# A change to a kernel

A Trainium2 kernel in raw Bass. Each change is traced through the code before it is run; then its result is given, and at the end why.

## The inputs

From the reference program:

~~~python
kernel_name = 'mk_perceiver_d2_seqx_r2_e4c3b0'
~~~

The reference program's inputs, by name, type and shape:

~~~text
x: float32 [1, 512, 512]
ctx_1024: float32 [1, 8192, 512]
mask_BxS2_bk0: bool [1, 8192]
mask_Bx1xSxS2_ik1: int32 [1, 1, 512, 8192]
L0_xattn_Wq: float32 [512, 512]
L0_xattn_bq: float32 [512]
L0_xattn_Wkv: float32 [1024, 512]
L0_xattn_bkv: float32 [1024]
L0_xattn_qn_w: float32 [32]
L0_xattn_qn_b: float32 [32]
L0_xattn_kn_w: float32 [32]
L0_xattn_kn_b: float32 [32]
L0_xattn_Wo: float32 [512, 512]
L0_xattn_bo: float32 [512]
L0_attn_w_qkv: float32 [512, 1536]
L0_attn_b_qkv: float32 [1536]
L0_attn_w_out: float32 [512, 512]
L0_attn_b_out: float32 [512]
L0_ffn_router: float32 [512, 8]
L0_ffn_W1: float32 [8, 512, 2048]
L0_ffn_W2: float32 [8, 2048, 512]
L1_xattn_Wq: float32 [512, 512]
L1_xattn_bq: float32 [512]
L1_xattn_Wk: float32 [512, 512]
L1_xattn_bk: float32 [512]
L1_xattn_Wv: float32 [512, 512]
L1_xattn_bv: float32 [512]
L1_xattn_Wo: float32 [512, 512]
L1_xattn_bo: float32 [512]
L1_attn_cantor_coords: float32 [1024]
L1_attn_Wq: float32 [512, 512]
L1_attn_Wk: float32 [512, 512]
L1_attn_Wv: float32 [512, 512]
L1_attn_Wo: float32 [512, 512]
L1_attn_bo: float32 [512]
L1_ffn_Wg: float32 [512, 8]
L1_ffn_W1: float32 [8, 512, 1024]
L1_ffn_W2: float32 [8, 1024, 512]
~~~

## The kernel

This version passes the check below. Parts that the changes do not touch are left out, as marked.

~~~python
from contextlib import ExitStack
import numpy as np
import concourse.bass as bass
from concourse import mybir
F32 = mybir.dt.float32
BF16 = mybir.dt.bfloat16
I32 = mybir.dt.int32
U8 = mybir.dt.uint8
ALU = mybir.AluOpType
ACT = mybir.ActivationFunctionType
AX = mybir.AxisListType
P = 128
D = 512
T = 512
NQ = T // P
DC = D // P
H = 16
HD = D // H
G = P // HD
S2 = 8192
KB = 512
NB = S2 // KB
KT_ = KB // P
E = 8
NR = 15
SCALE = float(HD) ** -0.5
NEG = -1.0e30
LOWEST = -3.0e38
WINDOW = 32
NP = 4
UNSUMMED = 2
BIAS_PARTS = (1, 3)
VEC = ["L0x_bq", "L0x_bk", "L0x_bv", "L0a_bq", "L0a_bk", "L0a_bv", "L1x_bq", "L1x_bk", "L1x_bv", "zero",
       "qn_w", "qn_b", "kn_w", "kn_b"]
C_N0, C_L0, C_N1, C_L1, C_NR, C_E, C_M = 0, 1, 32, 33, 64, 65, 81
def consts():
    p = np.arange(P)
    pick = (p % HD == 3) * 1.0
    rows = np.zeros((P, P))
    rows[:, 0:HD] = P + p[None, :HD]
    rows[:, HD:2 * HD] = p[:, None] % HD == p[None, :HD]
    rows[:, 2 * HD], rows[:, 2 * HD + 1] = p, pick
    rows[:, 2 * HD + 2], rows[:, 2 * HD + 3] = -NEG * pick, np.where(pick > 0, NEG, 1.0)
    at = np.arange(E * (E - 1))
    rows[:, 2 * HD + 4:2 * HD + 4 + E * (E - 1)] = at[None, :] % (E - 1) < at[None, :] // (E - 1)
    c = {"ident": np.eye(P), "group_mean": (p[:, None] // HD == p[None, :] // HD) / HD,
         "before": (p[:, None] < p[None, :]) * 1.0, "upto": (p[:, None] <= p[None, :]) * 1.0,
         "ones": np.ones((P, P)), "ramp": np.tile(p[None, :], (P, 1)) * 1.0,
         "chunk_cols": np.tile(p[None, :] // HD == p[None, :] % HD // (HD // DC), (P, 1)) * 1.0,
# ... lines 50 to 56 stand in the diff
    count = np.zeros((T, T))
    for off in range(-WINDOW, WINDOW):
        np.add.at(count, (i, np.clip(i + off, 0, T - 1)), 1.0)
    window = np.where(count > 0, np.log(np.maximum(count, 1.0)), NEG)
    out = np.zeros((2, 2, P, NQ, T), np.float32)
    for n, b in enumerate((later, window)):
        out[n, 0] = b.reshape(NQ, P, T).transpose(1, 0, 2)
        out[n, 1] = b.T.reshape(NQ, P, T).transpose(1, 0, 2)
    return out
def in_parts(a):
    bf = mybir.dt.np(BF16)
    parts = []
    for _ in range(3):
        parts.append(a.astype(bf))
        a = a - parts[-1].astype(np.float32)
    return np.stack(parts, axis=-3)
class Attention:
    def __init__(self, name, wq, wk, wv, wo, bo, fixed=None, count=None, norm=False, row_mask=False,
                 keys_begun=False, lists=None, first=False, slots=None):
        self.name, self.wq, self.wk, self.wv, self.wo, self.bo = name, wq, wk, wv, wo, bo
        self.fixed = fixed
        self.count = count
        self.norm = norm
        self.row_mask = row_mask
        self.keys_begun = keys_begun
        self.lists = lists
        self.first = first
        self.slots = slots
        self.keys_of, self.queries_of = [(0, KB)] * NQ, [(0, T)] * KT_
        if fixed is not None:
            self.keys_of = [(max(0, P * q - WINDOW) if fixed else P * q, min(KB, P * q + P + WINDOW) if fixed else KB)
                            for q in range(NQ)]
            self.queries_of = [(max(0, P * k - WINDOW) if fixed else 0, min(T, P * k + P + WINDOW) if fixed else P * k + P)
                               for k in range(KT_)]
        self.order = list(range(KT_))[::-1] if fixed == 0 else list(range(KT_))
# ... lines 92 to 105 left out
UNWAITED = []
def wait_alone(eng, sem, value):
    eng.wait_ge(sem, value)
    eng.sem_inc(UNWAITED[0], 1)
def to_raise(m, loops, further={}):
    fresh, m.fresh = m.fresh, []
    if not loops:
        return 0
    m.raises += [(sem, 1 + further.get(sem, 0)) for sem in fresh]
    return 1
def raise_all(nc, m):
    raises, m.raises = m.raises, []
    if not raises:
        return
    for sem, amount in raises:
        nc.gpsimd.sem_inc(sem, amount)
def one(j):
    return slice(j, j + 1) if isinstance(j, int) else bass.ds(j, 1)
def first_iterations(nc, i):
    return nc.s_assert_within(i, 0, NB // 4 - 1, skip_runtime_bounds_check_because="inside If(i < NB // 4)")
def active_loop(eng, n, body, also=None):
    with eng.Fori(0, NB // 4) as group:
        with eng.If(group * 4 < n):
            with eng.Fori(0, 4) as j:
                i = group * 4 + j
                with eng.If(i < n):
                    body(i)
                if also is not None:
                    also(i)
def over_blocks(eng, L, n, body):
    if L.fixed is not None:
        body(0)
        return
    active_loop(eng, n, body)
# ... lines 140 to 158 stand in the diff
            v = nc.vector
            v.memset(m.CTL[:, :], 0).then_inc(steps_done, 1)
            v.memset(m.MINUS1[:, :], -1.0).then_inc(steps_done, 1)
            v.memset(m.ONEB[:, :], 1.0).then_inc(steps_done, 1)
            dve.wait_ge(keys_known, 16)
            v.tensor_reduce(F, m.KM[0:NB, 0:KB], AX.X, ALU.max).then_inc(steps_done, 1)
# ... lines 165 to 177 stand in the diff
            t = nc.tensor
# ... lines 179 to 185 stand in the diff
def unmasked_blocks(nc, m, tag, unmasked, count):
    steps_done, products_done = m.sem(tag + "_dve"), m.sem(tag + "_pe")
    F, POS, LST, RF = m.small[0:NB, 80:81], m.small[0:NB, 82:83], m.small[0:NB, 84:84 + NB], m.small[:, 116:120]
    class Parts:
        listed, listed_at = steps_done, 12
        @staticmethod
        def vector(dve):
            v = nc.vector
            v.tensor_reduce(RF, unmasked, AX.X, ALU.max).then_inc(steps_done, 1)
            dve.wait_ge(steps_done, 1)
            v.tensor_scalar(m.RA[:, :], RF, 0.0, None, ALU.is_gt).then_inc(steps_done, 1)
            v.tensor_scalar(RF, RF, 0.0, None, ALU.is_le).then_inc(steps_done, 1)
            v.tensor_scalar(unmasked, unmasked, 0.0, None, ALU.is_gt).then_inc(steps_done, 1)
            dve.wait_ge(products_done, 1)
            v.tensor_reduce(F, m.bank[0][0:NB, 0:5], AX.X, ALU.add).then_inc(steps_done, 1)
            v.tensor_copy(m.RAROW[:, :], m.bank[1][:, :]).then_inc(steps_done, 1)
            dve.wait_ge(steps_done, 6)
            v.tensor_scalar(m.RN[:, :], m.RA[:, :], NEG, None, ALU.mult).then_inc(steps_done, 1)
            v.tensor_scalar(m.RNROW[:, :], m.RAROW[:, :], NEG, None, ALU.mult).then_inc(steps_done, 1)
            dve.wait_ge(steps_done, 8)
            v.tensor_scalar(F, F, 0.0, None, ALU.is_gt).then_inc(steps_done, 1)
            dve.wait_ge(products_done, 2)
            v.tensor_copy(POS, m.bank[2][0:NB, 0:1]).then_inc(steps_done, 1)
            dve.wait_ge(steps_done, 10)
            v.tensor_scalar(LST, m.ramp[0:NB, 1:NB + 1], POS, F, ALU.is_equal, ALU.mult).then_inc(steps_done, 1)
            dve.wait_ge(products_done, 3)
            v.tensor_copy(m.CTL[0:1, count:count + 1 + NB], m.bank[3][0:1, 0:1 + NB]).then_inc(steps_done, 1)
            dve.wait_ge(steps_done, 12)
        @staticmethod
        def counts(pe):
            t = nc.tensor
            pe.wait_ge(steps_done, 4)
            for q in range(NQ):
                t.matmul(m.bank[0][0:NB, 0:1], unmasked[:, q, :], m.ones[:, 0:1], start=q == 0, stop=q == NQ - 1)
            for q in range(NQ):
                t.matmul(m.bank[0][0:NB, 1 + q:2 + q], m.ones[:, 0:NB], RF[:, q:q + 1], start=False, stop=True,
                         skip_group_check=True)
            for q in range(NQ):
                last = t.matmul(m.bank[1][:, q * P:(q + 1) * P], m.RA[:, q:q + 1].to_broadcast([P, P]), m.ident[:, :],
# ... lines 225 to 227 left out
        def positions(pe):
            t = nc.tensor
            pe.wait_ge(steps_done, 9)
            t.matmul(m.bank[2][0:NB, 0:1], m.upto[0:NB, 0:NB], F, start=True, stop=True).then_inc(products_done, 1)
        @staticmethod
        def blocks(pe):
            t = nc.tensor
            pe.wait_ge(steps_done, 11)
            t.matmul(m.bank[3][0:1, 0:1], m.ones[0:NB, 0:1], F, start=True, stop=True)
            t.matmul(m.bank[3][0:1, 1:1 + NB], m.index[0:NB, 0:1], LST, start=True, stop=True).then_inc(products_done, 1)
    return Parts
def normalised_rows(nc, m, tag):
    steps_done, std_ready, transposed, copied = m.sem(tag + "_ln"), m.sem(tag + "_ln_sqrt"), m.sem(tag + "_ln_tr"), m.sem(tag + "_ln_xnt")
    ST, MV, SD = m.small[:, 0:24], m.small[:, 24:32], m.small[:, 32:36]
    class Parts:
# ... lines 243 to 260 left out
        def vector_copies(dve):
            v = nc.vector
            for c in (0, 2):
                dve.wait_ge(transposed, c + 1)
                v.tensor_copy(m.XNT[:, c, :], m.bank[c][:, :]).then_inc(copied, 1)
# ... lines 266 to 275 left out
        def tensor(pe):
            pe.wait_ge(steps_done, 14)
            for c in range(DC):
                for t in range(NQ):
                    last = nc.tensor.transpose(m.bank[c][:, t * P:(t + 1) * P], m.XN[:, t, c * P:(c + 1) * P], m.ident[:, :])
                last.then_inc(transposed, 1)
    return Parts
def normalised_tiles(nc, m, n, turned):
    steps_done, std_ready, transposed, copied = (m.sem(n + x) for x in ("_ln", "_ln_sqrt", "_ln_tr", "_ln_xnt"))
    ST, MV, SD = m.small[:, 0:24], m.small[:, 24:32], m.small[:, 32:36]
    STEPS = 5
    class Parts:
# ... lines 288 to 313 left out
        def turn(pe, q):
            pe.wait_ge(steps_done, STEPS * q + STEPS)
            for c in range(DC):
                last = nc.tensor.transpose(m.bank[turned[q]][:, c * P:(c + 1) * P], m.XN[:, q, c * P:(c + 1) * P], m.ident[:, :])
# ... lines 318 to 327 left out
def rows(g, n=HD):
    return slice(HD * g, HD * g + n)
def row_maxima(nc, m, L):
    n = L.name + "_max"
    dyn, norm = L.fixed is None, L.norm
    N = normalised_rows(nc, m, n) if dyn and not L.keys_begun else None
    U = unmasked_blocks(nc, m, n + "_blocks", m.UNMASKED[:, :, :], L.lists) if L.lists is not None else None
    S = active_blocks(nc, m, n + "_active", L.count) if L.first else None
# ... lines 336 to 339 left out
    steps_done, centred = m.sem(n + "_dve"), m.sem(n + "_centred", norm)
# ... lines 341 to 400 left out
    class Parts:
        @staticmethod
        def sync(sp):
            if S:
                sp.wait_ge(S.listed, S.listed_at)
# ... lines 406 to 424 left out
            if S:
                S.load_x(sp)
# ... lines 427 to 493 left out
        def tensor(pe):
            if S:
                S.tensor(pe)
# ... lines 497 to 524 left out
            def variances(j):
                pe.wait_ge(k_read, j * NK + DC - 1 + B)
                pe.wait_ge(squared, j * DC + DC + B)
                for c in range(DC):
                    last = t.matmul(m.bank[6][rows(c), :], m.head_cols[:, 0:HD], m.SQ[:, c, :], start=True, stop=True)
# ... lines 530 to 550 left out
            def spread(j, before, half, at):
                pe.wait_ge(inverse_ready, j * INVERTED + INVERTED + B)
                pe.wait_ge(scores_taken, before + at - 2)
                for e in range(2):
                    c = 2 * half + e
                    last = t.matmul(m.pair[at % 3][:, e, :], m.head_rows[rows(c), :], m.RSTD[rows(c), :],
                                    start=True, stop=True)
                last.then_inc(scores_ready, 1)
            def quad(i, at, k):
# ... lines 560 to 564 left out
                for half in range(2):
                    pe.wait_ge(scores_taken, first_pair(i) + max(0, at - 2 + half))
                    for e in range(2):
                        g = 2 * half + e
                        last = t.matmul(m.pair[(at + half) % 3][:, e, k0:k1], QF[rows(g), c, q * P:(q + 1) * P],
                                        m.KF[rows(g), c, k0:k1], start=True, stop=True)
# ... lines 571 to 601 left out
                    for d in range(DC):
                        project_keys(j, x, d)
            def all_queries(c):
                if norm:
                    pe.wait_ge(centred, 3 * c + 3)
                for d in range(DC):
                    project_queries(c, d)
            def query_variances(first):
                pe.wait_ge(q_read, first + 2)
                for c in (first, first + 1):
                    last = t.matmul(m.bank[6 + first // 2][rows(c), :], m.head_cols[:, 0:HD], m.SQ[:, c, :], start=True, stop=True)
                last.then_inc(q_variance, 1)
            def query_spread(first):
                pe.wait_ge(q_inverse, first // 2 + 1)
                for c in (first, first + 1):
                    t.matmul(m.bank[2 + c], m.head_rows[rows(c), :], m.RSTDQ[rows(c), :], start=True, stop=True).then_inc(q_spread, 1)
            if not dyn:
                all_keys(0, [0])
                all_queries(0)
                if U:
                    U.counts(pe)
                    all_keys(0, [1])
                    U.positions(pe)
                    all_queries(1)
                    U.blocks(pe)
                    pe.wait_ge(U.listed, U.listed_at)
                pe.wait_ge(wv_loaded, 16)
                scores(0, False)
                return 1
            if norm:
                pe.wait_ge(S.vectors, 16)
                for j, b in enumerate((L.bq, L.bk)):
                    last = t.matmul(m.bank[5][:, 4 * j:4 * j + 4], m.gmean[:, :], m.vec(b), start=True, stop=True)
                last.then_inc(biases_read, 1)
            if not begun:
# ... lines 637 to 644 stand in the diff
            all_queries(1)
            if norm:
                pe.wait_ge(inverse_ready, INVERTED + B)
                for half in range(2):
                    for e in range(2):
                        c = 2 * half + e
                        last = t.matmul(m.pair[1 + half][:, e, :], m.head_rows[rows(c), :], m.RSTD[rows(c), :], start=True, stop=True)
                    last.then_inc(scores_ready, 1)
                pe.wait_ge(k_read, NK + B)
                query_variances(0)
            all_queries(2)
            if not norm:
                all_queries(3)
            else:
                pe.wait_ge(centred, 3 * DC)
                project_queries(3, 0)
                pe.wait_ge(scores_taken, PRE + B)
                query_spread(0)
                for d in range(1, DC):
                    project_queries(3, d)
                query_variances(2)
                pe.wait_ge(q_scaled, 2)
            if not begun:
                pe.wait_ge(wv_loaded, 16)
            if S:
                pe.wait_ge(S.listed, S.listed_at)
            nb = blocks_to_do(pe, m, L)
            pe.wait_ge(q_read, DC)
            def body(i):
                with pe.If(i + 1 < nb):
                    scores(i, True)
                with pe.If(i + 1 >= nb):
                    if begun:
                        with pe.If(i < 1):
                            pe.wait_ge(context_loaded, 32 + B)
# ... lines 680 to 683 left out
        def scalar(act, at_last):
            if S:
                act.wait_ge(S.listed, S.listed_at)
# ... lines 687 to 693 left out
            def keys(j, c):
                if dyn:
                    act.wait_ge(keys_final, j * DC + B)
                act.wait_ge(k_projected, j * NK + c + 1 + B)
                b = m.vec(L.bk)[:, c:c + 1]
                bank = m.bank[6 + c % 2] if dyn else m.bank[6]
                if norm:
                    a.activation(m.SQ[:, c, :], bank, ACT.Square, bias=b).then_inc(squared, 1)
                a.activation((m.KW if dyn else m.KF)[:, c, :], bank, ACT.Identity, bias=b).then_inc(k_read, 1)
# ... lines 703 to 708 left out
                if free is not None:
                    act.wait_ge(scores_ready, chunk_scored(free, c))
                a.activation(m.KF[:, c, :], m.KW[:, c, :], ACT.Identity, bias=m.vec("kn_b")[:, 0:1],
                             scale=m.vec("kn_w")[:, 0:1]).then_inc(keys_final, 1)
            def values(i, kb):
                if dyn:
                    act.wait_ge(values_stored[kb], i * 16 + 16 + B)
                act.wait_ge(v_projected, i * KT_ + kb + 1 + B)
                a.activation(m.V[:, kb, :], value_bank(kb), ACT.Copy).then_inc(v_read, 1)
            def scaled_query(c):
                act.wait_ge(q_projected, c + 1)
                a.activation(QF[:, c, :], m.bank[7], ACT.Identity, bias=m.vec(L.bq)[:, c:c + 1], scale=SCALE).then_inc(q_read, 1)
            def squared_query(c):
                act.wait_ge(q_projected, c + 1)
                b = m.vec(L.bq)[:, c:c + 1]
                a.activation(m.SQ[:, c, :], m.bank[c % 2], ACT.Square, bias=b).then_inc(q_root, 1)
                a.activation(QF[:, c, :], m.bank[c % 2], ACT.Identity, bias=b).then_inc(q_read, 1)
            def query_roots(first):
                act.wait_ge(q_variance, first // 2 + 1)
                s = slice(HD * first, HD * (first + 2))
                a.activation(m.RSTDQ[s, :], m.bank[6 + first // 2][s, :], ACT.Sqrt, bias=m.EPS[s, :]).then_inc(q_root, 1)
            def finish_query(c):
                act.wait_ge(q_scaled, c + 1)
                a.activation(QF[:, c, :], QF[:, c, :], ACT.Identity, bias=m.vec("qn_b")[:, 0:1],
                             scale=m.vec("qn_w")[:, 0:1]).then_inc(query_ready, 1)
            if not dyn:
                act.wait_ge(steps_done, 2)
                for c in range(DC):
                    keys(0, c)
                    scaled_query(c)
                for kb in range(KT_):
                    values(0, kb)
                return nb
            if not begun:
# ... lines 743 to 752 stand in the diff
                query_roots(0)
                squared_query(2)
                finish_keys(0, 0, None)
                finish_query(0)
                finish_query(1)
                squared_query(3)
                finish_keys(0, 1, None)
                query_roots(2)
                finish_keys(0, 2, None)
                finish_keys(0, 3, None)
                finish_query(2)
                finish_query(3)
            if L.row_mask:
                act.wait_ge(first_bias, NQ)
            def masked(i):
                for q in range(NQ):
                    act.wait_ge(bias_ready, i * NQ + q + 1 + B)
                    a.activation(m.SQ[:, q, :], m.MB[:, q, :], ACT.Copy, accum_out=m.SUMS[:, q, one(i)]).then_inc(mask_summed, 1)
            def body(i):
                if L.row_mask:
                    masked(i)
                def count_one(u):
                    if counting:
                        with act.If(i < NB // 4):
                            count(first_iterations(nc, i), u)
                with act.If(i + 1 < nb):
                    keys(i + 1, 0)
                    keys(i + 1, 1)
                    count_one(0)
                    keys(i + 1, 2)
                    count_one(1)
                    keys(i + 1, 3)
                    if norm:
                        key_roots(i + 1)
# ... lines 787 to 818 left out
        def gpsimd(pool):
# ... lines 820 to 830 left out
            if S:
# ... lines 832 to 842 left out
            for c in range(DC):
                row = c * (HD // DC)
                g.tensor_copy(m.HEADROWS[:, c, :].rearrange("p (g n) -> p g n", n=HD),
                              m.ident.rearrange("p (g n) -> p g n", n=HD)[:, :, row:row + 1].to_broadcast([P, G, HD])
                              ).then_inc(zeroed, 1)
            if S:
                pool.wait_ge(S.listed, S.listed_at)
# ... lines 850 to 882 left out
        def vector(dve, at_last):
            if S:
                S.vector(dve)
# ... lines 886 to 895 left out
            def scale(j, half, before, pair):
                dve.wait_ge(scores_ready, before + 1)
# ... lines 898 to 902 left out
                dve.wait_ge(scores_taken, before + 1)
# ... lines 904 to 947 left out
                        with dve.If(i < 1):
                            scale_query(2)
                            scale_query(3)
                    if ahead and norm and k == MASK_AFTER:
                        key_mask(i + 1)
                    if ahead and norm and k in INVERSE_AFTER:
                        invert(i + 1, INVERSE_AFTER.index(k))
                if whole:
                    dve.wait_ge(scores_taken, first_pair(i) + (NPAIR if ahead else 2 * NS))
                    v.tensor_tensor(m.MX[:, :], m.MX[:, :], m.MXW[:, :], ALU.max).then_inc(maxima_done, 1)
                    wait_alone(dve, maxima_done, i + 1 + B)
            v.memset(m.MX[:, :], LOWEST).then_inc(steps_done, 1)
            if norm:
                v.memset(m.EPS[:, :], 1e-6).then_inc(steps_done, 1)
                dve.wait_ge(S.vectors, 16)
                for b in ("qn_w", "qn_b"):
                    v.tensor_scalar(m.vec(b), m.vec(b), SCALE, None, ALU.mult).then_inc(steps_done, 1)
                dve.wait_ge(biases_read, 1)
                for j, b in enumerate((L.bq, L.bk)):
                    v.tensor_tensor(m.vec(b), m.vec(b), m.bank[5][:, 4 * j:4 * j + 4], ALU.subtract).then_inc(steps_done, 1)
            elif not dyn:
                v.tensor_scalar(m.vec(L.bq), m.vec(L.bq), SCALE, None, ALU.mult).then_inc(steps_done, 1)
            else:
                v.tensor_scalar(m.RAROWS[:, :], m.RAROW[:, :], SCALE, None, ALU.mult).then_inc(steps_done, 1)
            if not dyn:
                dve.wait_ge(steps_done, 2)
                if U:
                    U.vector(dve)
                maxima(0, False)
                dve.wait_ge(scores_taken, 2 * NS)
                return nb
            if not begun:
                dve.wait_ge(S.weights, 16)
                for x in range(DC):
# ... lines 982 to 991 stand in the diff
                    invert(0, part)
                def invert_query(first):
                    dve.wait_ge(q_root, first + 2 + first // 2 + 1)
                    s = m.RSTDQ[HD * first:HD * (first + 2), :]
                    v.reciprocal(s, s).then_inc(q_inverse, 1)
                for half in range(2):
                    scale(0, half, B + half, m.pair[1 + half])
                invert_query(0)
                scale_query(0)
                scale_query(1)
                invert_query(2)
            else:
                dve.wait_ge(steps_done, 2)
                for c in range(DC):
                    dve.wait_ge(q_projected, c + 1)
                    v.scalar_tensor_tensor(QF[:, c, :], m.bank[c % 2], m.vec(L.bq)[:, c:c + 1],
                                           m.RAROWS[:, :], ALU.add, ALU.mult).then_inc(q_read, 1)
                    if c == 1:
                        first_row_bias()
            def body(i):
                if not norm:
                    maxima(i, True)
                    return
                with dve.If(i + 1 < nb):
                    maxima(i, True)
                with dve.If(i + 1 >= nb):
                    maxima(i, False)
                    at_last(dve)
            if L.row_mask:
                dve.wait_ge(first_bias, NQ)
            active_loop(dve, nb, body)
            if not whole:
                wait_alone(dve, scores_taken, first_pair(nb))
            return nb
# ... lines 1026 to 1030 left out
    A.first_loads = S.first_loads if S else None
    return A
def shifts(nc, m, L, A):
    n = L.name
    steps_done, transposed, summed, flags_written = (
        m.sem(n + x, used) for x, used in (("_shift_dve", True), ("_shift_tr", True), ("_shift_sums", L.row_mask), ("_shift_flags", L.row_mask)))
    even_written, odd_written = m.sem(n + "_shift_even"), m.sem(n + "_shift_odd")
    ORDER = (0, 1, 3, 2) if L.fixed is None else (0, 1, 2, 3)
    TURNED = [ORDER.index(c) + 1 for c in range(DC)]
    R = m.small[:, 0:64]
    parts = m.NMX.rearrange("p (a w) -> p a w", w=HD)
    class Parts:
# ... lines 1043 to 1068 left out
        def vector_copies(dve):
            for c in () if L.norm else (0, 2):
                dve.wait_ge(transposed, TURNED[c])
                nc.vector.tensor_copy(m.SHIFT[:, c, :], m.bank[4 + c]).then_inc(even_written, 1)
# ... lines 1073 to 1078 left out
        def tensor(pe, values_read, masks_summed):
            t = nc.tensor
            if L.row_mask:
                pe.wait_ge(steps_done, 1)
                pe.wait_ge(A.mask_summed, masks_summed)
                t.matmul(m.bank[0][0:1, 0:NQ * NB], m.ones[:, 0:1], m.SUMS[:, :, :], start=True, stop=True).then_inc(summed, 1)
            pe.wait_ge(steps_done, 4)
            for c in ORDER:
                if c > 1:
                    pe.wait_ge(A.v_read, values_read - (c != ORDER[-1]))
                for q in range(NQ):
                    at = (q * DC + c) * P
                    last = t.matmul(m.bank[4 + c][:, q * P:(q + 1) * P], m.NMX[:, at:at + P], m.IDB[:, :], start=True, stop=True)
                last.then_inc(transposed, 1)
    return Parts
def routing_of_tiles(nc, m, n, RS, router_loaded, rows_turned):
    logits_done, chosen, ranked, counted = (m.sem(n + x) for x in ("_logits", "_chosen", "_ranked", "_counted"))
    steps_done, hot_ready, first_rows = m.sem(n + "_rt_tiles"), m.sem(n + "_hot"), m.sem(n + "_first_rows")
# ... lines 1097 to 1104 left out
    ramp8 = m.ramp[:, 0:E]
# ... lines 1106 to 1109 left out
    class Parts:
# ... lines 1111 to 1137 left out
        def stay_busy(n, bank):
            for _ in range(n):
                nc.tensor.matmul(bank[:, :], m.ident[:, :], m.CON[:, 0:KB // P, :].rearrange("p k n -> p (k n)"),
                                 start=True, stop=True)
        @staticmethod
        def count(q):
            return nc.tensor.matmul(m.bank[COUNTS][0:E, 0:1], r3(SM)[:, q, :], m.ones[:, 0:1], start=q == 0, stop=q == NQ - 1)
        @staticmethod
        def add_before(k, b):
            tiles = [q for q in GROUPS[k] if q > b]
            out = m.bank[RANKS[k]][:, E * tiles[0]:E * tiles[-1] + E].rearrange("p (t e) -> p t e", e=E)
            return nc.tensor.matmul(out, m.ones[:, :], r3(SM)[:, b:b + 1, :].to_broadcast([P, len(tiles), E]), start=b == 0,
                                    stop=b == tiles[-1] - 1, skip_group_check=True)
        @staticmethod
        def rank_in_tiles(k):
            at = slice(E * GROUPS[k][0], E * GROUPS[k][-1] + E)
            return nc.tensor.matmul(m.bank[RANKS[k]][:, at], m.before[:, :], SM[:, at], start=k == 0, stop=k < 2, skip_group_check=True)
# ... lines 1155 to 1218 left out
def project_out(nc, m, L, router_loaded, weights_loaded):
# ... lines 1220 to 1225 left out
    OUT, TURNED = ((0, 7, 6, 5), (1, 2, 3, 1)) if routed else ((5, 6, 7, 0), SPREAD)
# ... lines 1227 to 1231 left out
    N = normalised_tiles(nc, m, n, TURNED)
    R = routing_of_tiles(nc, m, n, L.slots, router_loaded, N.ready) if routed else None
    biased = L.bv != "zero"
    chunk_final = chunk_ready if biased else normalised
    class Parts:
# ... lines 1237 to 1242 left out
        def sum_columns(pe, sum_taken, sums, added_up, additions, unsummed):
            t = nc.tensor
            for h in range(2):
                if h:
                    pe.wait_ge(added_up, additions - 1)
                def column_sums(c, tile, q0, q1, last):
                    for g in range(G):
                        product = t.matmul(m.bank[DEN[h]][rows(g), q0:q1], m.chunk_cols[:, rows(c)], tile[:, g, q0:q1],
# ... lines 1251 to 1281 left out
        def tensor(pe):
            t = nc.tensor
            def columns_of_two_tiles(bank, W):
                for d in range(DC):
                    t.matmul(bank[:, 0:2 * P], W[:, d, 0:P], m.XNT[:, d, 0:2 * P], start=d == 0, stop=d == DC - 1)
            if routed:
                R.parts.tensor_weights(pe)
            for q in range(NQ):
                if q == 1:
                    Parts.spread_inverses(pe, 1)
                if q:
                    Parts.project(pe, q)
                if routed and q > 1:
                    R.parts.logits(pe, q - 2)
                if routed and q == NQ - 1:
                    R.parts.first_ranks(pe)
                if q:
                    N.turn(pe, q - 1)
            if routed:
                R.parts.stay_busy(2, m.bank[4])
                N.turn(pe, NQ - 1)
                R.parts.logits(pe, NQ - 2)
                R.parts.begin_ranks(pe)
                R.parts.first_hot_rows(pe, 0)
                R.parts.logits(pe, NQ - 1)
                R.parts.second_ranks(pe)
                R.parts.first_hot_rows(pe, 1)
                R.parts.last_ranks(pe)
                return
            pe.wait_ge(weights_loaded, 32)
            pe.wait_ge(N.ready, 2)
            columns_of_two_tiles(m.bank[6], m.WK)
            N.turn(pe, NQ - 1)
            columns_of_two_tiles(m.bank[7], m.WQ)
# ... lines 1316 to 1321 left out
        def scalar(act):
            a = nc.scalar
            a.activation(m.WARM[:, 0:1], m.ones[0:1, 0:1], ACT.Sqrt)
# ... lines 1325 to 1329 left out
            for q in range(NQ):
                N.root(act, q)
                if q:
                    N.copy(act, q - 1)
            N.copy(act, NQ - 1)
            act.wait_ge(N.ready, NQ)
        @staticmethod
        def vector(dve):
# ... lines 1338 to 1345 left out
            for q in range(NQ):
# ... lines 1347 to 1349 left out
                N.vector(dve, q)
# ... lines 1351 to 1359 left out
def weighted_values(nc, m, L, weights, A):
# ... lines 1361 to 1379 left out
    class Parts:
# ... lines 1381 to 1421 left out
        def tensor(pe, nb):
            t = nc.tensor
            def times_values(i, s):
# ... lines 1425 to 1431 left out
                for g in range(G):
                    h = G * c + g
                    last = t.matmul(m.bank[6 + c % 2][rows(g), q0:q1], m.V[:, kt[k], HD * h:HD * h + HD],
# ... lines 1435 to 1437 left out
            def scores(i, s, flag):
# ... lines 1439 to 1454 left out
                for g in range(G if biases else 0):
                    if g % 2 == 0:
                        pe.wait_ge(exp_ready, max(0, 2 * s - 2 + g // 2))
                    for j, (a, b) in enumerate(biases):
                        t.matmul(out(g, a, b), m.IDB[:, :], m.MBF[j][:, kt[k], a:b], start=j == 0, stop=False,
                                 skip_group_check=True)
                def products(begun):
                    for g in range(G):
                        if not begun and g % 2 == 0:
                            pe.wait_ge(exp_ready, i * (2 * NS) + max(0, 2 * s - 2 + g // 2) + B)
                        t.matmul(out(g), m.KF[rows(g), c, ks], m.QF[rows(g), c, q0:q1], start=not begun, stop=False,
# ... lines 1466 to 1468 left out
                else:
                    with pe.If(flag > 0):
                        for g in range(G):
                            if g % 2 == 0:
                                pe.wait_ge(exp_ready, i * (2 * NS) + max(0, 2 * s - 2 + g // 2) + B)
                            t.matmul(out(g), m.IDB[:, :], m.MBK[:, kt[k], q0:q1], start=True, stop=False)
# ... lines 1475 to 1478 left out
                for g in range(G):
                    last = t.matmul(out(g), stationary[rows(g, NROW), :], m.SHIFT[rows(g, NROW), c, q0:q1], start=False, stop=True,
# ... lines 1481 to 1547 left out
        def vector(dve, nb):
# ... lines 1549 to 1596 left out
            M.vector_copies(dve)
# ... lines 1598 to 1650 left out
def mixture(nc, m, tag, w1, w2, F, RS, probs, relu2, A, W, following=None, result=None):
# ... lines 1652 to 1654 left out
    steps_done, products_done, exp_ready = (m.sem(tag + x) for x in ("_rt_dve", "_rt_pe", "_rt_act"))
    scattered, gathered = m.sem(tag + "_scattered"), [m.sem(f"{tag}_gathered{j}") for j in range(2 * NQ)]
    next_loaded, next_keys, next_copied = (m.sem(f"{tag}_next{x}") for x in ("_loaded", "_keys", "_copied"))
    N = normalised_tiles(nc, m, tag + "_next", (2, 3, 4, 5)) if following else None
# ... lines 1659 to 1682 left out
    ramp8 = m.ramp[:, 0:E].unsqueeze(1).to_broadcast([P, NQ, E])
# ... lines 1684 to 1702 left out
    class Parts:
        @staticmethod
        def vector(dve):
# ... lines 1706 to 1727 left out
            do(v.tensor_scalar(LE, m.ramp[0:E, 0:16], CU, None, ALU.is_ge))
# ... lines 1729 to 1744 left out
            do(v.tensor_copy(m.CTL[0:1, C_E:C_E + E], m.ramp[0:1, 0:E]))
            dve.wait_ge(products_done, 2)
            do(v.tensor_copy(m.CTL[0:1, C_E + E:C_E + 16], m.bank[6][0:1, E:16]))
            m.mark["listed"] = m.steps
# ... lines 1749 to 1752 left out
            do(v.scalar_tensor_tensor(T1[:, 0:E], m.ramp[:, 0:E], -float(RS), T1[:, 0:E], ALU.mult, ALU.add))
# ... lines 1754 to 1780 left out
            def shares_of_last():
                do(v.tensor_scalar(LB, LB, float(RS), float(RS * (E - 1)), ALU.mult, ALU.add))
                do(v.tensor_scalar(REL, m.GS[:, :], LB, None, ALU.subtract))
                for q in range(NQ):
                    j = 2 * q
                    do(v.tensor_scalar(SHARE[:, q * P:(q + 1) * P], m.ramp[:, :], REL[:, j:j + 1], m.GW[:, j:j + 1],
                                       ALU.is_equal, ALU.mult))
                    do(v.tensor_scalar(SHARE1, m.ramp[:, :], REL[:, j + 1:j + 2], m.GW[:, j + 1:j + 2],
# ... lines 1789 to 1826 left out
            for q in range(NQ):
                add_gathered(q)
                if following:
                    dve.wait_ge(x_added, 2 * q + 2)
                    N.vector(dve, q)
# ... lines 1832 to 1837 left out
        def sync(sp):
# ... lines 1839 to 1854 left out
            sp.wait_ge(steps_done, m.mark["listed"])
# ... lines 1856 to 1877 left out
        def gpsimd(pool):
# ... lines 1879 to 1886 left out
            pool.wait_ge(steps_done, m.mark["listed"])
# ... lines 1888 to 1898 left out
        def scalar(act):
# ... lines 1900 to 1910 left out
            with act.Fori(0, NR) as i:
                with act.If(i < nr):
# ... lines 1913 to 1937 left out
                    if XTRA:
                        wait_alone(act, extra_output_copied, i + 1 + B)
                        for j in range(D // P):
                            act.dma_start(YS[bass.ds(i, 1), P:RS, j * P:(j + 1) * P].rearrange("a s n -> (a s) n"),
                                          YX[rows(j), :]).then_inc(extra_stored, 16)
            if following:
                act.wait_ge(tokens_copied, nr + B)
                for c in range(DC):
# ... lines 1946 to 1948 left out
                    if c < 2:
                        N.root(act, c)
                N.copy(act, 0)
                N.copy(act, 1)
                for q in (2, 3):
                    N.root(act, q)
                    N.copy(act, q)
                act.wait_ge(next_copied, DC)
                act.wait_ge(N.ready, NQ)
        @staticmethod
        def tensor(pe):
# ... lines 1960 to 1966 left out
            t.matmul(R.rounds_bank[0:E, 0:1], m.upto[0:E, 0:E], RD, start=True, stop=True)
            t.matmul(R.rounds_bank[:, E:2 * E], RD.to_broadcast([E, P]), m.before[0:E, 0:E], start=True, stop=True)
            t.matmul(R.rounds_bank[:, 16:17], RD.to_broadcast([E, P]), m.ones[0:E, 0:1], start=True, stop=True).then_inc(products_done, 1)
# ... lines 1970 to 1972 left out
            t.matmul(m.bank[6][0:1, 0:16], m.ones[0:E, 0:1], LE, start=True, stop=True).then_inc(products_done, 1)
            def transposes(i):
                pe.wait_ge(rows_loaded, (i - 1) * 16 + B)
                for d in range(DC):
                    out = tokens[:, d // 2, (d % 2) * RS:(d % 2) * RS + RS]
                    for b in range(PARTS):
                        last = t.transpose(out[:, b * RP:(b + 1) * RP], ROWS[:, b, d * P:(d + 1) * P], m.ident[0:RP, 0:RP])
# ... lines 1980 to 1988 left out
            def further_slots(i):
                for k in range(NF):
                    pe.wait_ge(w2_loaded[k], i * 16 + 16 + B)
                    pe.wait_ge(hidden_copied, i * NF + k + 1 + B)
                    for f in range(4):
                        last = t.matmul(YXB[rows(f), :], HS[:, 4 * k + f, P:RS], W2[k][:, f, :],
# ... lines 1995 to 2000 left out
            with pe.Fori(0, NR) as i:
                with pe.If(i < nr):
# ... lines 2003 to 2015 left out
                    with pe.If(i >= 1):
                        with pe.If(i + 1 < nr):
                            transposes(i + 1)
                        if result is not None:
                            with pe.If(i + 1 >= nr):
                                for q in range(NQ):
                                    last = t.transpose(m.bank[5][:, q * P:(q + 1) * P], SHARE[:, q * P:(q + 1) * P], m.ident[:, :])
# ... lines 2023 to 2037 left out
                    if XTRA:
                        pe.wait_ge(extra_copied, i + 1 + B)
                        for j in range(D // P):
                            last = t.matmul(YXB[rows(j), 0:P], m.fold[:, 0:XTRA], YX4[:, j * P:(j + 1) * P], start=True, stop=True)
                        last.then_inc(extra_summed, 1)
            if following:
# ... lines 2044 to 2054 left out
                N.turn(pe, 0)
                N.turn(pe, 1)
                pe.wait_ge(next_copied, 2)
                pe.wait_ge(N.ready, 2)
                query_columns(0, 0, 2 * P)
                N.turn(pe, 2)
                query_columns(1, 0, 2 * P)
                N.turn(pe, 3)
                pe.wait_ge(N.ready, 3)
# ... lines 2064 to 2066 left out
def build(nc, d, out):
    with ExitStack() as ctx:
# ... lines 2069 to 2074 left out
        def sem(name, used=True):
            if not used:
                return None
            m.open_sems.append(nc.alloc_semaphore(name=name))
            m.fresh.append(m.open_sems[-1])
            return m.open_sems[-1]
        def layer_done():
            m.left_sems, m.open_sems = m.open_sems, []
        m.sem = sem
# ... lines 2084 to 2087 left out
        m.PB, m.PS = sb("PB", [P, 2, G, T]), sb("PS", [P, G, T])
        m.ACC = sb("ACC", [P, 2, DC, T])
        m.OACC, m.DACC = m.ACC[:, 0], m.ACC[:, 1]
        def big(k, n=1):
            return m.BIG[:, k * DC * KB:(k + n) * DC * KB]
        m.KW, m.SQ = (big(k).rearrange("p (c n) -> p c n", c=DC) for k in (0, 1))
        m.COUNT = [big(2 + k).bitcast(I32).rearrange("p (q n) -> p q n", q=NQ) for k in range(4)]
        rest = 6 * DC * KB
        m.JUNK = m.BIG[:, rest:rest + 2 * KB].bitcast(BF16).rearrange("p (b n) -> p b n", n=KB)
        m.RSTDQ = m.BIG[:, rest:rest + KB]
        m.RSTD = m.BIG[:, rest + 2 * KB:rest + 3 * KB]
        m.KEYROW = m.BIG[:, rest + 3 * KB:rest + 3 * KB + KB // 2].bitcast(BF16)
        m.PE_ = big(0, 4).rearrange("p (b g n) -> p b g n", b=NP, g=G)
        m.SHIFT = m.BIG[:, rest:rest + DC * T // 2].bitcast(BF16).rearrange("p (c n) -> p c n", c=DC)
        m.PSUMS = [m.PB[:, 0], m.PB[:, 1], m.PS[:, :, :], big(7).rearrange("p (g n) -> p g n", g=G)]
        m.WQ, m.WK, m.WV = (sb(x, [P, DC, D]) for x in ("WQ", "WK", "WV"))
        m.MASK = sb("MASK", [P, 2, NQ, KB])
        m.MI, m.MB = m.MASK[:, 0].bitcast(I32), m.MASK[:, 1]
        m.MASKED, m.FILL = m.MASK[:, 1, 0, :], m.MASK[:, 1, 1, :]
        m.MBK = m.BIG[:, 5 * DC * KB:5 * DC * KB + KT_ * T // 2].bitcast(BF16).rearrange("p (b n) -> p b n", n=T)
        two = m.CT[:, :, :].bitcast(BF16).rearrange("p c n -> p (c n)").rearrange("p (j c n) -> p j c n", j=2, c=KT_)
        m.MBF = [two[:, 0], two[:, 1], m.MASK[:, 0, 0:2, :].bitcast(BF16).rearrange("p a (b n) -> p (a b) n", n=T)]
        m.RAROW, m.RNROW, m.RAROWS = sb("RAROW", [P, T]), sb("RNROW", [P, T]), sb("RAROWS", [P, T])
        m.HEADROWS = m.DACC[:, 3, :].rearrange("p (c n) -> p c n", n=P)
        m.NMX = m.DACC[:, 1:3, :].rearrange("p c n -> p (c n)").bitcast(BF16)
        m.QF, m.CTV = m.XN, m.XNT
        m.CON, m.VT = sb("CON", [P, len(CONST), P]), sb("VT", [P, len(VEC), 4])
        m.IDB, m.ONEB = (sb(x, [P, P], BF16) for x in ("IDB", "ONEB"))
        m.KMW, m.KBIAS = sb("KM", [P, KB // 4], I32), sb("KBIAS", [P, KT_])
        m.KM = m.KMW[:, :].bitcast(U8)
        m.MX, m.MXW = sb("MX", [P, H * NQ]), sb("MXW", [P, H * NQ])
        m.RA, m.RN, m.WR = sb("RA", [P, NQ]), sb("RN", [P, NQ]), sb("WR", [P, DC, E])
        m.GS, m.GW, m.GSI = sb("GS", [P, 2 * NQ]), sb("GW", [P, 2 * NQ]), sb("GSI", [P, 2 * NQ], I32)
        m.UNMASKED = m.SUMS = sb("UNMASKED", [P, NQ, NB])
        m.WARM = sb("WARM", [1, 4])
        m.EPS, m.MINUS1 = sb("EPS", [P, 1]), sb("MINUS1", [P, 1])
        m.small, m.CTL = sb("small", [P, 264]), sb("CTL", [1, C_M + NB + 1], I32)
        tiles = {k: m.CON[:, i, :] for i, k in enumerate(CONST)}
        m.ident, m.gmean, m.before, m.upto, m.ones, m.ramp, m.rows, m.chunk_cols, m.head_cols, m.head_rows = (
            tiles[k] for k in CONST)
        at = CONST.index("ramp")
        m.wide_ramp = m.CON[:, at:at + 2, :].rearrange("p k n -> p (k n)")[:, 0:P + HD]
        m.fold, m.index, m.pick = m.rows[:, HD:2 * HD], m.rows[:, 2 * HD:2 * HD + 1], m.rows[:, 2 * HD + 1:2 * HD + 2]
        m.earlier = m.rows[:, 2 * HD + 4:2 * HD + 4 + E * (E - 1)]
        m.mask_factor, m.mask_offset = m.rows[:, 2 * HD + 2:2 * HD + 3], m.rows[:, 2 * HD + 3:2 * HD + 4]
        m.vec = lambda name: m.VT[:, VEC.index(name), :]
        banks = ctx.enter_context(nc.psum_tensor("banks", [P, 8, 512], F32))
        m.bank = [banks[:, i, :] for i in range(8)]
        m.pair = [banks[:, 2 * i:2 * i + 2, :] for i in range(3)]
        m.KSAVE = nc.dram_tensor("k_saved", (NB + 1, P, DC, KB), F32, kind="Internal").ap()
        m.VSAVE = nc.dram_tensor("v_saved", (NB + 1, P, KT_, D), F32, kind="Internal").ap()
        m.XS, m.YS = (nc.dram_tensor(x, ((NR + 1) * (P + HD), D), F32, kind="Internal").ap() for x in ("x_slots", "y_slots"))
        UNWAITED[:] = [nc.alloc_semaphore(name="unwaited")]
        attention(nc, m, Attention("L0x", "L0x_wq", "L0x_wk", "L0x_wv", "L0x_wo", 0, count=C_N0, norm=True, first=True),
                  ((m.WK, "L0a_wk"), (m.WQ, "L0a_wq")))
        layer_done()
        L1x = Attention("L1x", "L1x_wq", "L1x_wk", "L1x_wv", "L1x_wo", 2, count=C_N1, row_mask=True, keys_begun=True)
        def first_mixture(A, W):
            return mixture(nc, m, "L0f", "L0f_w1", "L0f_w2", 2048, P + HD, False, False, A, W, following=L1x)
        attention(nc, m, Attention("L0a", "L0a_wq", "L0a_wk", "L0a_wv", "L0a_wo", 1, fixed=0, lists=C_N1, slots=P + HD),
                  ((m.WR, "L0f_router"),), first_mixture)
        layer_done()
        attention(nc, m, L1x, ((m.WK, "L1a_wk"), (m.WQ, "L1a_wq")))
        layer_done()
        def second_mixture(A, W):
            return mixture(nc, m, "L1f", "L1f_w1", "L1f_w2", 1024, P, True, True, A, W, result=out)
        attention(nc, m, Attention("L1a", "L1a_wq", "L1a_wk", "L1a_wv", "L1a_wo", 3, fixed=1, slots=P), ((m.WR, "L1f_router"),),
                  second_mixture)
        nc.clear_and_free_semaphores(m.open_sems)
        nc.all_engine_barrier()
def laid_out(i):
    a = {k: np.asarray(v) for k, v in i.items()}
    d = {"x": a["x"][0]}
    d["ctx"] = a["ctx_1024"][0].reshape(NB, KB, DC, P).transpose(0, 3, 2, 1)
    mask = a["mask_Bx1xSxS2_ik1"][0, 0]
    d["mask_q"] = mask.reshape(NQ, P, NB, KB).transpose(2, 1, 0, 3)
    d["mask_k"] = mask.T.reshape(NB, KT_, P, T).transpose(0, 2, 1, 3)
# ... lines 2165 to 2187 left out
    d["consts"] = consts()
# ... lines 2189 to 2202 left out
~~~

## The check

Each version is built for the chip and then run in the instruction-level simulator with its race detector on. The run must end, and the outputs must be finite and agree with the reference within bounds. A version can fail by a data race, a semaphore race, a deadlock, NaN or inf, wrong values, a read of memory that it has not written, or a refusal by the build. The simulator fills memory that was never written with NaN and refuses most reads of bytes that still belong to an earlier tile.

## Change 1, to the kernel above

~~~diff
--- before.py
+++ after.py
@@ -50,7 +50,8 @@
          "head_cols": (p[:, None] // HD == p[None, :] % G) / HD,
          "head_rows": (p[:, None] % HD == p[None, :] // HD) * 1.0, "rows": rows}
     return np.concatenate([c[k] for k in CONST], axis=1).astype(np.float32)
-CONST = ["ident", "group_mean", "before", "upto", "ones", "ramp", "rows", "chunk_cols", "head_cols", "head_rows"]
+CONST = ["upto", "ones", "ramp", "rows", "group_mean", "ident", "before", "chunk_cols", "head_cols", "head_rows"]
+FIRST = 5
 def fixed_biases():
     i = np.arange(T)
     later = np.where(i[None, :] >= i[:, None], 0.0, NEG)
@@ -140,19 +141,21 @@
 def active_blocks(nc, m, tag, count):
     weights_loaded, vectors_loaded, x_loaded = m.sem(tag + "_wk"), m.sem(tag + "_vectors"), m.sem(tag + "_x")
     steps_done, products_done, loaded = m.sem(tag + "_dve"), m.sem(tag + "_pe"), m.sem(tag + "_loaded")
-    keys_known = m.sem(tag + "_keymask")
+    keys_known, rest_loaded = m.sem(tag + "_keymask"), m.sem(tag + "_loaded_rest")
     F, POS, LST = m.small[0:NB, 80:81], m.small[0:NB, 82:83], m.small[0:NB, 84:84 + NB]
     class Parts:
-        listed, listed_at = steps_done, 9
+        listed, listed_at = steps_done, 8
         weights, vectors, x = weights_loaded, vectors_loaded, x_loaded
+        tables = rest_loaded
         @staticmethod
         def first_loads(sp):
             sp.dma_start(m.KMW[0:NB, :], m.d["keymask"]).then_inc(keys_known, 16)
-            sp.dma_start(m.CON[:, :, :], m.d["consts"].rearrange("p (k n) -> p k n", n=P)).then_inc(loaded, 16)
+            sp.dma_start(m.CON[:, 0:FIRST, :], m.d["consts"].rearrange("p (k n) -> p k n", n=P)[:, 0:FIRST, :]).then_inc(loaded, 16)
             sp.dma_start(m.VT[:, :, :], m.d["vectors"].rearrange("p (v c) -> p v c", c=4)).then_inc(vectors_loaded, 16)
             sp.dma_start(m.WK[:, :, :], m.d["L0x_wk"].rearrange("(c p) n -> p c n", p=P)).then_inc(weights_loaded, 16)
         @staticmethod
         def load_x(sp):
+            sp.dma_start(m.CON[:, FIRST:, :], m.d["consts"].rearrange("p (k n) -> p k n", n=P)[:, FIRST:, :]).then_inc(rest_loaded, 16)
             sp.dma_start(m.X[:, :, :], m.d["x"].rearrange("(t p) d -> p t d", p=P)).then_inc(x_loaded, 16)
         @staticmethod
         def vector(dve):
@@ -165,13 +168,17 @@
             dve.wait_ge(steps_done, 4)
             v.tensor_scalar(F, F, 0.0, None, ALU.is_gt).then_inc(steps_done, 1)
             dve.wait_ge(loaded, 16)
-            v.tensor_copy(m.IDB[:, :], m.ident[:, :]).then_inc(steps_done, 1)
             dve.wait_ge(products_done, 1)
             v.tensor_copy(POS, m.bank[2][0:NB, 0:1]).then_inc(steps_done, 1)
-            dve.wait_ge(steps_done, 7)
+            dve.wait_ge(steps_done, 6)
             v.tensor_scalar(LST, m.ramp[0:NB, 1:NB + 1], POS, F, ALU.is_equal, ALU.mult).then_inc(steps_done, 1)
             dve.wait_ge(products_done, 2)
             v.tensor_copy(m.CTL[0:1, count:count + 1 + NB], m.bank[3][0:1, 0:1 + NB]).then_inc(steps_done, 1)
+            dve.wait_ge(steps_done, 8)
+        @staticmethod
+        def last_table(dve):
+            dve.wait_ge(rest_loaded, 16)
+            nc.vector.tensor_copy(m.IDB[:, :], m.ident[:, :]).then_inc(steps_done, 1)
             dve.wait_ge(steps_done, 9)
         @staticmethod
         def tensor(pe):
@@ -179,7 +186,7 @@
             pe.wait_ge(loaded, 16)
             pe.wait_ge(steps_done, 5)
             t.matmul(m.bank[2][0:NB, 0:1], m.upto[0:NB, 0:NB], F, start=True, stop=True).then_inc(products_done, 1)
-            pe.wait_ge(steps_done, 8)
+            pe.wait_ge(steps_done, 7)
             t.matmul(m.bank[3][0:1, 0:1], m.ones[0:NB, 0:1], F, start=True, stop=True)
             t.matmul(m.bank[3][0:1, 1:1 + NB], m.index[0:NB, 0:1], LST, start=True, stop=True).then_inc(products_done, 1)
     return Parts
@@ -637,8 +644,8 @@
                 for x in range(DC):
                     pe.wait_ge(keys_centred, 3 * x + 3)
                     all_keys(0, [x])
-                    if x == DC - 2:
-                        N.tensor(pe)
+                pe.wait_ge(S.tables, 16)
+                N.tensor(pe)
                 variances(0)
                 pe.wait_ge(N.ready, DC)
             all_queries(0)
@@ -743,10 +750,9 @@
                 act.wait_ge(steps_done, 6)
                 keys(0, 0)
                 N.root(act)
-                for c in range(1, DC - 1):
+                for c in range(1, DC):
                     keys(0, c)
                 N.copies(act)
-                keys(0, DC - 1)
                 key_roots(0)
                 squared_query(0)
                 squared_query(1)
@@ -982,10 +988,12 @@
                     centre(dve, v, m.WK, m.small[:, 120:120 + DC * H], keys_centred, x)
                 dve.wait_ge(S.x, 16)
                 N.vector(dve)
+                S.last_table(dve)
                 dve.wait_ge(wq_loaded, 16)
                 for x in range(DC):
                     centre(dve, v, m.WQ, m.small[:, 184:184 + DC * H], centred, x)
-                N.vector_copies(dve)
+                    if x == 1:
+                        N.vector_copies(dve)
             if norm:
                 key_mask(0)
                 for part in range(4):
~~~

### Trace

1. Hunks in order.
   - `CONST` is reordered to upto 0, ones 1, ramp 2, rows 3, group_mean 4, ident 5, before 6, chunk_cols 7, head_cols 8, head_rows 9. `FIRST = 5` is new.
   - `active_blocks`: new semaphore `rest_loaded`, `listed_at` 9 to 8, the `m.CON` load split at slot 5, and the second half moved into `load_x`.
   - `vector`: the `m.IDB` copy moves to `last_table`, waits become 6 and 8, and `last_table` ends at 9.
   - `tensor` of `active_blocks`: wait 8 becomes 7.
   - PE in `row_maxima`: `N.tensor` moves after all keys, behind `S.tables`.
   - ACT: `keys(0, 3)` moves ahead of `N.copies`.
   - DVE: `S.last_table` comes after `N.vector`, and `N.vector_copies` comes after the second WQ centring.

2. Host layout against slots. `consts()` returns `np.concatenate([c[k] for k in CONST], axis=1)`, so the DRAM data follow the new order. `tiles = {k: m.CON[:, i, :] for i, k in enumerate(CONST)}` also follows it, so `tiles["ident"]` is slot 5, where the identity lands. `FIRST = 5` covers upto, ones, ramp, rows and group_mean. By name, those are what the active list and the bias means need. The split is sound for anything looked up by name.

3. Are the `m.` names looked up by name? The line is `m.ident, m.gmean, m.before, m.upto, m.ones, m.ramp, m.rows, m.chunk_cols, m.head_cols, m.head_rows = (tiles[k] for k in CONST)`. This unpacks by position, the left side keeps the old order, and no hunk touches it. With the new `CONST`:
   - `m.ident` = slot 0 (upto data)
   - `m.gmean` = slot 1 (ones data)
   - `m.before` = slot 2 (ramp data)
   - `m.upto` = slot 3 (rows data)
   - `m.ones` = slot 4 (group_mean data)
   - `m.ramp` = slot 5 (ident data)
   - `m.rows` = slot 6 (before data)
   - the last three are unchanged.

   The count is ten on each side, so Python accepts it. `m.wide_ramp` uses `CONST.index("ramp")` = 2 and takes slots 2 and 3. There the first 32 columns of rows do continue the ramp, so it remains correct. The seven permuted names are wrong.

4. Semaphore counts in `active_blocks`. DVE increments: CTL 1, MINUS1 2, ONEB 3, reduce 4, `is_gt` 5, POS 6, LST 7, CTL copy 8, IDB 9. PE waits 5 before the first product and 7 before the last two. DVE waits 6 before LST, which covers POS and F. `listed_at` = 8 is the CTL copy. `last_table` waits `rest_loaded` 16 and then 9. The renumbering closes.

5. Early reads under the permuted names. DVE has waited `loaded` 16, which covers slots 0 to 4 only. It then runs `v.tensor_scalar(LST, m.ramp[0:NB, 1:NB + 1], POS, F, ...)`. By step 3, `m.ramp` is slot 5, which is written only by `m.CON[:, FIRST:, :]` in `load_x`, whose completion is `rest_loaded`. Neither DVE nor PE has waited on it: DVE's wait is in `last_table`, much later. Similarly, `m.index` is `m.rows[:, 64:65]`, now in slot 6, and PE reads it in `t.matmul(m.bank[3][0:1, 1:1 + NB], m.index[0:NB, 0:1], LST, ...)` after only `loaded` and `steps_done` 7.

6. Could the second load have landed by accident? `sync(sp)` shows `sp.wait_ge(S.listed, S.listed_at)` at its head and `S.load_x(sp)` further down at the same indentation; the lines between are left out. If both are in one method, the load is issued only after `steps_done` reaches 8, which is after the LST read (7) and the PE product feeding the CTL copy. The reads then always precede the first write of slots 5 and 6: never-written memory, with no race because listed orders read before write. If a method boundary is hidden there and the load starts earlier, nothing orders it against those reads, which would be a race. The printed lines favour the first.

7. Values in the first trip. `POS` is `m.upto` (rows data, `P + m` in its first 16 columns) times F: finite but wrong, up to 16 × (128 + m). LST compares NaN from slot 5 with POS. Were these reads let through, then whether the comparison yields zero or NaN, the next product would multiply LST by NaN from slot 6, so `bank[3][0:1, 1:17]` would be NaN. The count product uses group_mean column 0, giving at most 16/32 = 0.5 instead of 16. The block list in `m.CTL` would therefore be converted from NaN and later serve as control data. Even if slots 5 and 6 were filled, the list would be wrong.

8. Does the PE/ACT reordering deadlock? PE finishes `all_keys(0, [3])`, waits `S.tables`, then waits `steps_done` 14 in `N.tensor`. ACT does `N.root` before `keys(0, 1)`, so the statistics from `N.vector` are not held by the moved keys call. DVE finishes `N.vector`, then `last_table`, then centres WQ 0 and 1, then waits `transposed`. PE needs no WQ chunk before transposing. ACT's `keys(0, 3)` waits `k_projected` 4 + B, given before `N.tensor`. No cycle appears. Transposes use banks 0 to 3 and key reads use banks 6 and 7, so ACT's moved read does not meet the transposes. The projection waits inside the omitted lines cannot be checked.

9. `steps_done` used with `m.IDB`. `last_table` raises the active-blocks semaphore, a different one from `row_maxima`'s `n + "_dve"`, so it does not disturb the latter's counts. IDB is copied from `m.ident`, now slot 0 (upto triangular data), so its contents are wrong as well. The transposes in `N.tensor` also use this triangular matrix. These are later faults.

10. `gmean` product: `t.matmul(m.bank[5]..., m.gmean[:, :], m.vec(b))` reads slot 1, loaded and finite but holding ones. It is wrong and comes later than step 5.

11. Weighing. The certain fault is the positional unpack of the reordered `CONST`. It would eventually give wrong values everywhere, but the first meeting is earlier: `m.ramp` and `m.index` now point into the half not yet loaded, so DVE and PE read bytes nobody has written, and a block list built from them would be garbage. A race is the alternative if `load_x` is issued before the list is done. The forecast is a read of never-written memory in `active_blocks`.

Verdict before the run: it reads memory that it has not written, or goes out of bounds (chance of passing: 2 in 100).

### Result

The version read memory that it had not written, or went out of bounds.

~~~text
RuntimeError: Attempt to read data for sbuf tensor CON (id: 23) accessed memory that's uninitialized
~~~

## Trying a fix

Steps 3, 5 and 6 found it: `CON` in the message is the table tile, and the positional unpack puts `m.ramp` in slot 5 and `m.index` in slot 6, beyond `FIRST = 5`. Names must follow `CONST`; Pool's `HEADROWS` read of the true `m.ident` also needs `S.tables`.

~~~diff
--- before.py
+++ after.py
@@ -847,4 +847,6 @@
                 g.memset(m.PSUMS[c], 0.0).then_inc(zeroed, 1)
             g.memset(m.OACC[:, :, :], 0.0).then_inc(zeroed, 1)
+            if S:
+                pool.wait_ge(S.tables, 16)
             for c in range(DC):
                 row = c * (HD // DC)
@@ -2132,5 +2134,5 @@
         m.small, m.CTL = sb("small", [P, 264]), sb("CTL", [1, C_M + NB + 1], I32)
         tiles = {k: m.CON[:, i, :] for i, k in enumerate(CONST)}
-        m.ident, m.gmean, m.before, m.upto, m.ones, m.ramp, m.rows, m.chunk_cols, m.head_cols, m.head_rows = (
+        m.upto, m.ones, m.ramp, m.rows, m.gmean, m.ident, m.before, m.chunk_cols, m.head_cols, m.head_rows = (
             tiles[k] for k in CONST)
         at = CONST.index("ramp")
~~~

Each name again points to its own data, and the active list reads only slots 0 to 4 after `loaded`. PE, DVE and now Pool wait for the rest before reading `m.ident`. The added wait cannot stall the list, which needs nothing from Pool in the printed lines. The remaining risk lies in left-out lines: another early reader of slots 5 to 9, or a wait in `sync` on Pool before `load_x`. A pass is likely. Chance of passing: 80 in 100.

The patched version passed the check.

The pass confirms the renamed left side together with the kept load split and reordering, though not on a chip. The rename cures the fault. The cause's "Pool's `HEADROWS` read of the true `m.ident` also needs `S.tables`" guesses at the left-out Pool lines: the read needs the second load done, but a wait there may already cover it. The wait may be more order than needed; the change stays whole.

## Why change 1 failed

The deciding rules are in the code (names on the left of the unpack are bound by position, and each half of `CON` has its own load) and in the check (a version can fail by a read of memory that it has not written). Before the change the two orders agreed and one load filled all of `CON`, so `loaded` covered each table.

A chip would be harmed too (not run): by the code slot 5 never receives the ramp and the count product reads `group_mean` data in slot 4, so the active-block list would be wrong.

The trace in hindsight. The forecast was right, and by the real cause: steps 3 and 5 decided the case, and they hold.

The recount agrees: increments 5 (`is_gt`), 6 (`POS`), 7 (`LST`), 8 (`CTL`), 9 (`IDB`); seven misnamed tables; at most 16/32 = 0.5 for the count.

Step 6 rested on left-out lines of `sync` and said so. The result is the unwritten read, as it expected, but the message does not show where `load_x` is issued. Step 2 went too far with "The split is sound for anything looked up by name": the true `m.ident` lies in the second load, and the step did not check Pool's `HEADROWS` copy, whose earlier waits are in left-out lines. Step 8 left projection waits open; the pass of the patched version shows that the reordered PE, ACT and DVE work satisfies the check. The wrong tables of steps 9 and 10 share the same cause, and the patched version has none of them.

To carry over. When a change reorders a list of constants and splits its load, check every place that unpacks the list by position, then map each name to its slot and to the load its first reader has waited for.
